# Feed-forward weights loaded and ternarised earlier in the preamble: weight-load order, absolute sums, scales, and the first ternary transposes on PE

A Trainium2 kernel in raw Bass, reviewed for correctness before it was run.

## The reference

~~~python
import numpy as np
import jax
import jax.numpy as jnp
def _softmax(x, axis=-1):
    return jax.nn.softmax(x, axis=axis)
def _gelu(x):
    return jax.nn.gelu(x, approximate=True)
def _silu(x):
    return jax.nn.silu(x)
def _sigmoid(x):
    return jax.nn.sigmoid(x)
def _layernorm(x, axis=-1, eps=1e-05):
    m = jnp.mean(x, axis=axis, keepdims=True)
    v = jnp.var(x, axis=axis, keepdims=True)
    return (x - m) / jnp.sqrt(v + eps)
def _scatter_add(tgt, idx, src, axis=0):
    return tgt.at[idx].add(src)
def _segment_sum(src, seg, n):
    return jax.ops.segment_sum(src, seg, n)
kernel_name = 'mk_seq_postln_d1_jaxref_r8_73e5c8'
def setup_inputs(seed: int=0):
    np.random.seed(seed)
    _w = jnp.asarray
    def _L0_attn_setup():
        import jax, jax.numpy as jnp
        import numpy as np
        B, S, D = (1, 256, 256)
        KV_RANK, Q_RANK = (64, 192)
        H, HKV = (16, 16)
        DR, DN, DV = (64, 128, 128)
        THETA = 10000.0
        def _rope_tables(seq_len, dim):
            inv_freq = 1.0 / THETA ** (jnp.arange(0, dim, 2, dtype=jnp.float32) / dim)
            ang = jnp.arange(seq_len, dtype=jnp.float32)[:, None] * inv_freq[None, :]
            return (jnp.cos(ang), jnp.sin(ang))
        def _apply_rope(t, cos, sin):
            te, to = (t[..., 0::2], t[..., 1::2])
            c, s = (cos[None, :, None, :], sin[None, :, None, :])
            re = te * c - to * s
            ro = te * s + to * c
            return jnp.stack([re, ro], axis=-1).reshape(t.shape)
        key = jax.random.key(seed)
        ks = jax.random.split(key, 9)
        w = lambda k, i, o: jax.random.normal(k, (i, o), jnp.float32) * 0.02
        return {'x': jax.random.normal(ks[0], (B, S, D), jnp.float32), 'w_dkv': w(ks[1], D, KV_RANK), 'w_kr': w(ks[2], D, DR), 'w_uk': w(ks[3], KV_RANK, HKV * DN), 'w_uv': w(ks[4], KV_RANK, HKV * DV), 'w_dq': w(ks[5], D, Q_RANK), 'w_qr': w(ks[6], Q_RANK, H * DR), 'w_uq': w(ks[7], Q_RANK, H * DN), 'w_o': w(ks[8], H * DV, D)}
    _L0_attn_in = _L0_attn_setup()
    def _L0_ffn_setup():
        import jax, jax.numpy as jnp
        import numpy as np
        D_MODEL = 256
        HIDDEN = int(2 * D_MODEL * 4 / 3)
        def ternary_quant(w):
            s = jnp.mean(jnp.abs(w))
            q = jnp.clip(jnp.round(w / s), -1.0, 1.0) * s
            return w + jax.lax.stop_gradient(q - w)
        key = jax.random.key(seed)
        k0, k1, k2, k3 = jax.random.split(key, 4)
        x = jax.random.normal(k0, (4, 512, D_MODEL), dtype=jnp.float32)
        std_in = 1.0 / np.sqrt(D_MODEL)
        std_h = 1.0 / np.sqrt(HIDDEN)
        w1 = jax.random.uniform(k1, (HIDDEN, D_MODEL), jnp.float32, -std_in, std_in)
        w3 = jax.random.uniform(k2, (HIDDEN, D_MODEL), jnp.float32, -std_in, std_in)
        w2 = jax.random.uniform(k3, (D_MODEL, HIDDEN), jnp.float32, -std_h, std_h)
        return {'x': x, 'w1': w1, 'w3': w3, 'w2': w2}
    _L0_ffn_in = _L0_ffn_setup()
    _d = {'L0_attn_x': _L0_attn_in['x'], 'L0_attn_w_dkv': _L0_attn_in['w_dkv'], 'L0_attn_w_kr': _L0_attn_in['w_kr'], 'L0_attn_w_uk': _L0_attn_in['w_uk'], 'L0_attn_w_uv': _L0_attn_in['w_uv'], 'L0_attn_w_dq': _L0_attn_in['w_dq'], 'L0_attn_w_qr': _L0_attn_in['w_qr'], 'L0_attn_w_uq': _L0_attn_in['w_uq'], 'L0_attn_w_o': _L0_attn_in['w_o'], 'L0_ffn_w1': _L0_ffn_in['w1'], 'L0_ffn_w3': _L0_ffn_in['w3'], 'L0_ffn_w2': _L0_ffn_in['w2']}
    _x0 = _d['L0_attn_x']
    _d['L0_attn_x'] = jax.random.normal(jax.random.fold_in(jax.random.key(seed), 1), (2, 1024, 256), dtype=_x0.dtype)
    del _x0
    return _d
def reference(L0_attn_x, L0_attn_w_dkv, L0_attn_w_kr, L0_attn_w_uk, L0_attn_w_uv, L0_attn_w_dq, L0_attn_w_qr, L0_attn_w_uq, L0_attn_w_o, L0_ffn_w1, L0_ffn_w3, L0_ffn_w2):
    def _L0_attn_ref(x, w_dkv, w_kr, w_uk, w_uv, w_dq, w_qr, w_uq, w_o):
        import jax, jax.numpy as jnp
        import numpy as np
        B, S, D = (1, 256, 256)
        KV_RANK, Q_RANK = (64, 192)
        H, HKV = (16, 16)
        DR, DN, DV = (64, 128, 128)
        THETA = 10000.0
        def _rope_tables(seq_len, dim):
            inv_freq = 1.0 / THETA ** (jnp.arange(0, dim, 2, dtype=jnp.float32) / dim)
            ang = jnp.arange(seq_len, dtype=jnp.float32)[:, None] * inv_freq[None, :]
            return (jnp.cos(ang), jnp.sin(ang))
        def _apply_rope(t, cos, sin):
            te, to = (t[..., 0::2], t[..., 1::2])
            c, s = (cos[None, :, None, :], sin[None, :, None, :])
            re = te * c - to * s
            ro = te * s + to * c
            return jnp.stack([re, ro], axis=-1).reshape(t.shape)
        b, s, d = x.shape
        cos, sin = _rope_tables(s, DR)
        c_kv = x @ w_dkv
        c_q = x @ w_dq
        k_r = _apply_rope((x @ w_kr).reshape(b, s, 1, DR), cos, sin)
        k_r = jnp.broadcast_to(k_r, (b, s, HKV, DR))
        k_n = (c_kv @ w_uk).reshape(b, s, HKV, DN)
        k = jnp.concatenate([k_r, k_n], axis=-1)
        q_r = _apply_rope((c_q @ w_qr).reshape(b, s, H, DR), cos, sin)
        q_n = (c_q @ w_uq).reshape(b, s, H, DN)
        q = jnp.concatenate([q_r, q_n], axis=-1)
        v = (c_kv @ w_uv).reshape(b, s, HKV, DV)
        scale = 1.0 / jnp.sqrt(jnp.float32(DR + DN))
        scores = jnp.einsum('bqhd,bkhd->bhqk', q, k) * scale
        attn = jax.nn.softmax(scores, axis=-1)
        out = jnp.einsum('bhqk,bkhd->bqhd', attn, v)
        out = out.reshape(b, s, H * DV)
        return out @ w_o
    def _L0_ffn_ref(x, w1, w3, w2):
        import jax, jax.numpy as jnp
        import numpy as np
        D_MODEL = 256
        HIDDEN = int(2 * D_MODEL * 4 / 3)
        def ternary_quant(w):
            s = jnp.mean(jnp.abs(w))
            q = jnp.clip(jnp.round(w / s), -1.0, 1.0) * s
            return w + jax.lax.stop_gradient(q - w)
        w1q = ternary_quant(w1)
        w3q = ternary_quant(w3)
        w2q = ternary_quant(w2)
        h1 = jnp.einsum('bsd,hd->bsh', x, w1q)
        h3 = jnp.einsum('bsd,hd->bsh', x, w3q)
        g = jax.nn.silu(h1) * h3
        return jnp.einsum('bsh,dh->bsd', g, w2q)
    x = L0_attn_x
    x = _layernorm(x + _L0_attn_ref(x, L0_attn_w_dkv, L0_attn_w_kr, L0_attn_w_uk, L0_attn_w_uv, L0_attn_w_dq, L0_attn_w_qr, L0_attn_w_uq, L0_attn_w_o), axis=-1)
    x = _layernorm(x + _L0_ffn_ref(x, L0_ffn_w1, L0_ffn_w3, L0_ffn_w2), axis=-1)
    return x
_drawn_inputs = setup_inputs
def setup_inputs(seed=0):
    import zlib
    import numpy as np
    out = dict(_drawn_inputs(seed))
    spreads = {}
    factors = {'L0_attn_w_dkv': 8.0,
     'L0_attn_w_kr': 8.0,
     'L0_attn_w_uk': 8.0,
     'L0_attn_w_uv': 8.0,
     'L0_attn_w_dq': 8.0,
     'L0_attn_w_qr': 8.0,
     'L0_attn_w_uq': 8.0,
     'L0_attn_w_o': 8.0}
    for name, (base, spread) in spreads.items():
        noise = np.random.default_rng([zlib.crc32(name.encode()), seed]).standard_normal(out[name].shape)
        drawn = base * np.exp(spread * noise) if base else spread * noise
        out[name] = jnp.asarray(drawn.astype(out[name].dtype))
    for name, factor in factors.items():
        out[name] = (out[name] * factor).astype(out[name].dtype)
    return out
~~~

## The kernel before

This version passed the check below.

Parts that the change does not touch are left out, as marked.

~~~python
import math
from contextlib import ExitStack
import numpy as np
import concourse.bass as bass
from concourse import mybir
B, S, D = 2, 1024, 256
H, DR, DN, DV = 16, 64, 128, 128
KVR, QR = 64, 192
HID = 682
THETA = 10000.0
EPS = 1e-5
P = 128
QT = S // P
KT = S // P
KC = D // P
PAIRS = H // 2
HALF = S // 2
GROUPS = 4
HT = -(-HID // P)
LAST = HID - (HT - 1) * P
W = 3 * HT * D
PROB_UP = 2.0 ** 14
VAL_UP = 2.0 ** 8
TILES = 4 * 4
EXP0, PT0, LO0, PV0, OUT0, ROW0, Y0, STORED0, READ0 = 2, 4, 2, 1, 1, 1, 2, 1, 1
def rope_tables():
# ... lines 27 to 30 left out
    return np.ascontiguousarray(np.tile(cos, (4, 1))), np.ascontiguousarray(np.tile(sin, (4, 1)))
def build(nc, x, w_dkv, w_kr, w_uk, w_uv, w_dq, w_qr, w_uq, w_o, w1, w3, w2, cos, sin, out):
    F = mybir.dt.float32
    R = mybir.dt.float32r
    F16 = mybir.dt.float16
    I32 = mybir.dt.int32
    ALU = mybir.AluOpType
    ACT = mybir.ActivationFunctionType
    AX = mybir.AxisListType
    SCALE = 1.0 / math.sqrt(DR + DN)
# ... lines 41 to 43 left out
    ternary = nc.dram_tensor("ternary", [P, W], F, kind="Internal").ap()
    wvo_low = nc.dram_tensor("wvo_low", [P, PAIRS * D], F, kind="Internal").ap()
    ctx = ExitStack()
    with ctx:
        def sem(name):
            return ctx.enter_context(nc.semaphore(name))
        def sb(stack, name, shape, dt):
            return stack.enter_context(nc.sbuf_tensor(name, shape, dt))
# ... lines 52 to 93 left out
        PT_BYTES = KT * S * 2
        (res1,), AT = lay(WORK_AT, ("res1", [P, 4, D], F))
        assert AT <= SHARED_AT + 2 * PT_BYTES
        (xr, res0, x1a), _ = lay(
            SHARED_AT + 3 * PT_BYTES, ("xr", [P, QT, D], F), ("res0", [P, 4, D], F), ("x1a", [P, 4, D], F))
        (x1b, x1T_hi0, x1T_lo0), AT = lay(
            SHARED_AT + 2 * PT_BYTES, ("x1b", [P, 4, D], F), ("x1T_hi0", [P, KC, HALF], R),
            ("x1T_lo0", [P, KC, HALF], R))
        assert AT <= SHARED_AT + 3 * PT_BYTES
        def tok(halves, t):
            return halves[t // 4][:, t % 4, :]
        xr_h, res, x1 = (xr[:, 0:4, :], xr[:, 4:8, :]), (res0, res1), (x1a, x1b)
        act = QO[:, 0, :].rearrange("p (t q) -> p t q", t=2)
        gate = QO[:, 2, :].rearrange("p (t q) -> p t q", t=2)
        (x1T_hi1,), _ = lay(QO_AT + 4 * S, ("x1T_hi1", [P, KC, HALF], R))
        (x1T_lo1,), _ = lay(QO_AT + 3 * 4 * S, ("x1T_lo1", [P, KC, HALF], R))
        (g_hi, g_lo), AT = lay(QO_AT + 4 * 4 * S, ("g_hi", [P, HT, HALF], R), ("g_lo", [P, HT, HALF], R))
        assert AT <= QO_AT + 14 * 4 * S
        yo = tuple(QO[:, 14 + h, :].rearrange("p (t d) -> p t d", d=D) for h in range(2))
        x1T_hi, x1T_lo = (x1T_hi0, x1T_hi1), (x1T_lo0, x1T_lo1)
        (wuq_a, wuq_b, wuk, wuv, wo, wqr), AT = lay(
            QO_AT, ("wuq_a", [P, H * DN], F), ("wuq_b", [QR - P, H * DN], F), ("wuk", [KVR, H * DN], F),
            ("wuv", [KVR, H * DV], F), ("wo", [P, H, D], F), ("wqr", [P, 2, H * DR], F))
        (ones, asum), AT = lay(AT, ("ones", [P, P], F), ("asum", [P, 4], F))
        assert AT <= HEAD_AT
        (tern,), AT = lay(HEAD_AT, ("tern", [P, W], R))
        (below,), AT = lay(AT, ("below", [P, HT * D], F))
        assert AT <= SHARED_AT
        (w13, w2n, wT, AT_sb), _ = lay(
            WORK_AT, ("w13", [P, 2, HT, D], F), ("w2n", [P, KC, HT * P], F), ("wT", [P, 2, QR + 2 * KVR], F),
            ("AT", [P, 2, 2, P], F))
        ff = (w13[:, 0, :, :].rearrange("p t d -> p (t d)"), w13[:, 1, :, :].rearrange("p t d -> p (t d)"),
              w2n[:, :, :].rearrange("p t h -> p (t h)"))
        assert top[0] <= 4 * arena.shape[1], (top[0], 4 * arena.shape[1])
        Sa = ctx.enter_context(nc.psum_tensor("Sa", [P, S], F))
        Sb = ctx.enter_context(nc.psum_tensor("Sb", [P, S], F))
        Ta = ctx.enter_context(nc.psum_tensor("Ta", [P, HALF], F))
        Tb = ctx.enter_context(nc.psum_tensor("Tb", [P, HALF], F))
        Oa = ctx.enter_context(nc.psum_tensor("Oa", [P, HALF], F))
        Ob = ctx.enter_context(nc.psum_tensor("Ob", [P, HALF], F))
        SS, TS, OS = (Sa, Sb), (Ta, Tb), (Oa, Ob)
        SQ = (Sa[:, 0:HALF], Sa[:, HALF:S], Sb[:, 0:HALF], Sb[:, HALF:S])
        Y_BANKS = (SQ[2], SQ[3], SQ[2], SQ[3], SQ[2], SQ[3], Ta[:, :], Tb[:, :])
        FF = (SQ[2], SQ[3], Ta[:, :], Tb[:, :])
        held = sem("held")
        const_ready = sem("const_ready")
        w_qk_in = (sem("w_qk_in0"), sem("w_qk_in1"))
        w_o_in = tuple(sem(f"w_o_in{i}") for i in range(4))
        w_uv_in = sem("w_uv_in")
        w_qr_in, w_ff_in = sem("w_qr_in"), sem("w_ff_in")
        pad_ready = sem("pad_ready")
        wt_ps, wt_sb = sem("wt_ps"), sem("wt_sb")
        prod_ps, at_sb, back_ps = sem("prod_ps"), sem("at_sb"), sem("back_ps")
        wvo_hid, wvo_sb, wvo_out = sem("wvo_hid"), sem("wvo_sb"), sem("wvo_out")
        prod_hi, prod_lo = sem("prod_hi"), sem("prod_lo")
        qr_hi, qr_lo = sem("qr_hi"), sem("qr_lo")
        ff_sum, abs_done, ff_mean, ff_step = sem("ff_sum"), sem("abs_done"), sem("ff_mean"), sem("ff_step")
        ff_tern, ff_ps, ff_sb, ff_out = sem("ff_tern"), sem("ff_ps"), sem("ff_sb"), sem("ff_out")
        proj_in = sem("proj_in")
        w_small = sem("w_small")
        xT_ps, xT_sb = sem("xT_ps"), sem("xT_sb")
        kv_ps, cqa_ps, cqb_ps = sem("kv_ps"), sem("cqa_ps"), sem("cqb_ps")
        k_lat, k_step, k_hi = sem("k_lat"), sem("k_step"), sem("k_hi")
        v_ps, v_hi = sem("v_ps"), sem("v_hi")
        cq_hid, cq_lod = sem("cq_hid"), sem("cq_lod")
        q_ps, rope_mul, rope_sum, lat_out = sem("q_ps"), sem("rope_mul"), sem("rope_sum"), sem("lat_out")
        turned_out = (sem("even_out"), sem("odd_out"))
        q_split_hi, q_split_lo = sem("q_split_hi"), sem("q_split_lo")
        scores_ready, max_ready, exp_done = sem("scores_ready"), sem("max_ready"), sem("exp_done")
        pt_ps, pt_hi, pt_lo = sem("pt_ps"), sem("pt_hi"), sem("pt_lo")
        pv_done, rden_ready, row_ps, row_ready = sem("pv_done"), sem("rden_ready"), sem("row_ps"), sem("row_ready")
        wide_ready = sem("wide_ready")
        out_ready, out_hi, out_lo = sem("out_ready"), sem("out_hi"), sem("out_lo")
        wvo_in = sem("wvo_in")
        xr_in, tt_in = sem("xr_in"), sem("tt_in")
        att_ps, att_res, ln_step, ln_pow = sem("att_ps"), sem("att_res"), sem("ln_step"), sem("ln_pow")
        x1_ready, x1T_ps, x1T_hid, x1T_lod = sem("x1_ready"), sem("x1T_ps"), sem("x1T_hid"), sem("x1T_lod")
        h_ps, silu_done, gate_done = sem("h_ps"), sem("silu_done"), sem("gate_done")
        ghi_done, glo_done, y_ps, y_res = sem("ghi_done"), sem("glo_done"), sem("y_ps"), sem("y_res")
        y_ready, y_out, y_stored = sem("y_ready"), sem("y_out"), sem("y_stored")
        y_read = sem("y_read")
        block = ctx.enter_context(nc.Block())
        def hold(eng, s, value):
            eng.wait_ge(s, value)
            eng.sem_inc(held, 1)
        @block.sync
        def _(sp):
            def absorbed_weights(part, heads):
                cols = slice(heads[0] * DN, heads[1] * DN)
                sp.dma_start(wuq_a[:, cols], w_uq[0:P, cols]).then_inc(w_qk_in[part], 16)
                sp.dma_start(wuq_b[:, cols], w_uq[P:QR, cols]).then_inc(w_qk_in[part], 16)
                if part:
                    sp.dma_start(wuk[:, cols], w_uk[:, cols]).then_inc(w_qk_in[part], 16)
                    sp.dma_start(wuv[:, cols], w_uv[:, cols]).then_inc(w_qk_in[part], 16)
            def output_weights(part):
                heads = slice(4 * part, 4 * part + 4)
                sp.dma_start(wo[:, heads, :], wo_v[:, heads, :]).then_inc(w_o_in[part], 16)
            absorbed_weights(0, (0, 4))
            output_weights(0)
            absorbed_weights(1, (4, H))
            output_weights(1)
            output_weights(2)
            sp.wait_ge(pad_ready, 3)
            for i, w in enumerate((w1, w3)):
                sp.dma_start(w13[:, i, 0:HT - 1, :],
                             w[0:(HT - 1) * P, :].rearrange("(t p) d -> p t d", p=P)).then_inc(w_ff_in, 16)
                sp.dma_start(w13[0:LAST, i, HT - 1, :], w[(HT - 1) * P:HID, :]).then_inc(w_ff_in, 16)
            sp.dma_start(w2n[:, :, 0:HID], w2.rearrange("(t p) h -> p t h", p=P)).then_inc(w_ff_in, 16)
            output_weights(3)
            sp.dma_start(wqr[:, 0, :], w_qr[0:P, :]).then_inc(w_qr_in, 16)
            sp.dma_start(wqr[0:64, 1, :], w_qr[P:QR, :]).then_inc(w_qr_in, 16)
            sp.dma_start(wqr[64:128, 1, :], w_qr[P:QR, :]).then_inc(w_qr_in, 16)
            with sp.Fori(0, B) as b:
                sp.wait_ge(pv_done, b * 2 * PAIRS + PV0)
                sp.dma_start(xq[:, :, :], x_v[b]).then_inc(proj_in, 16)
                for kc in range(KC):
                    rows = slice(kc * P, (kc + 1) * P)
                    sp.dma_start(wkr[:, kc, :], w_kr[rows, :]).then_inc(proj_in, 16)
                    sp.dma_start(wkv[:, kc, DR:P], w_dkv[rows, :]).then_inc(proj_in, 16)
                    sp.dma_start(wdq[:, kc, :], w_dq[rows, 0:P]).then_inc(proj_in, 16)
                    for a in range(2):
                        sp.dma_start(wdq_b[:, kc, a, :], w_dq[rows, P:QR]).then_inc(proj_in, 16)
                sp.dma_start(tcos[:, :], cos).then_inc(proj_in, 16)
                sp.dma_start(tsin[:, :], sin).then_inc(proj_in, 16)
                for g in range(GROUPS):
                    if g == 3:
                        hold(sp, y_stored, b + STORED0)
                    for j in range(2):
                        sp.wait_ge(rope_sum, b * 2 * GROUPS + 2 * g + j + 1)
                        for s in range(4):
                            sp.dma_start(QO[32 * j:32 * j + 32, 4 * g + s, :],
                                         turned[32 * s:32 * s + 32, j, :]).then_inc(turned_out[j], 16)
                hold(sp, scores_ready, b * TILES * PAIRS + TILES * PAIRS)
                sp.wait_ge(wvo_out, 16)
                sp.dma_start(Wvo_lo[:, :, :].rearrange("p j d -> p (j d)").bitcast(F), wvo_low).then_inc(wvo_in, 16)
                sp.wait_ge(pv_done, b * 2 * PAIRS + PV0 + 2 * PAIRS - 1)
                sp.dma_start(xr[:, :, :], x_v[b]).then_inc(xr_in, 16)
                sp.wait_ge(ff_out, 16)
                sp.wait_ge(pt_ps, b * 2 * TILES * PAIRS + 2 * TILES * PAIRS + PT0)
                sp.dma_start(TT[:, :].bitcast(F), ternary).then_inc(tt_in, 16)
        @block.gpsimd
        def _(pool):
            nc.gpsimd.memset(ident[:, :], 0.0).then_inc(const_ready, 1)
            nc.gpsimd.memset(ones[:, :], 1.0).then_inc(const_ready, 1)
            nc.gpsimd.memset(minus_half[:, :], -0.5).then_inc(const_ready, 1)
            pool.wait_ge(const_ready, 3)
            nc.gpsimd.affine_select(out=ident[:, :], in_=ident[:, :], compare_op=ALU.not_equal, fill=1.0, base=0,
                                    pattern=[[-1, P]], channel_multiplier=1).then_inc(const_ready, 1)
            for i in range(2):
                nc.gpsimd.memset(w13[:, i, HT - 1, :], 0.0).then_inc(pad_ready, 1)
            nc.gpsimd.memset(w2n[:, :, HID:HT * P], 0.0).then_inc(pad_ready, 1)
            pool.sem_inc(y_stored, STORED0)
            with pool.Fori(0, B) as b:
                def split_low(tile, pair, a):
                    pool.wait_ge(q_split_hi, pair * 2 + a + 1)
# ... lines 249 to 317 left out
                pool.wait_ge(y_out, b * 32 + 32)
                pool.sem_inc(y_stored, 1)
        @block.scalar
        def _(act_):
            def copy(o, i, scale=1.0):
                return nc.scalar.activation(o, i, ACT.Copy, scale=scale)
            act_.dma_start(wuk[:, 0:4 * DN], w_uk[:, 0:4 * DN]).then_inc(w_uv_in, 16)
            act_.dma_start(wuv[:, 0:4 * DV], w_uv[:, 0:4 * DV]).then_inc(w_uv_in, 16)
            act_.sem_inc(exp_done, EXP0)
            act_.sem_inc(row_ready, ROW0)
            def weights_out(h):
                act_.wait_ge(wt_ps, h + 1)
                if h >= 2:
                    act_.wait_ge(prod_ps, h - 1)
                copy(wT[:, h % 2, :], TS[h % 2][:, 0:QR + 2 * KVR]).then_inc(wt_sb, 1)
            def products_out(j):
                act_.wait_ge(prod_ps, 2 * j + 2)
                if j >= 2:
                    act_.wait_ge(back_ps, j - 1)
                bank = OS[j % 2]
                copy(AT_sb[:, j % 2, 0, :], bank[:, 0:P])
                copy(AT_sb[:, j % 2, 1, :].rearrange("p (c r) -> p c r", c=2),
                     bank[:, P:QR].unsqueeze(1).broadcast_to([P, 2, QR - P])).then_inc(at_sb, 1)
            def product_high(j):
                act_.wait_ge(back_ps, j + 1)
                tile = 4 * (j // 2) + 2 + j % 2
                copy(Wq_hi[:, tile, :, :], SQ[j % 2][:, 0:256].rearrange("p (c m) -> p c m", c=2)).then_inc(prod_hi, 1)
            def absolute_sum(i):
                act_.wait_ge(w_ff_in, 80)
                act_.wait_ge(pad_ready, 3)
                if i == 2:
                    act_.wait_ge(abs_done, 1)
                nc.scalar.activation(below[:, :], ff[i], ACT.Abs, accum_out=asum[:, i:i + 1]).then_inc(abs_done, 1)
            def rotary_high(j, c):
                act_.wait_ge(w_qr_in, 48)
                src = wqr[:, c, :].rearrange("p (g m two) -> p two g m", two=2, m=P)[:, j]
                copy(Wq_hi[:, j::4, c, :], src).then_inc(qr_hi, 1)
            weights_out(0)
            weights_out(1)
            for h in range(H):
                if h % 2:
                    products_out(h // 2)
                elif h:
                    product_high(h // 2 - 1)
                if h + 2 < H:
                    weights_out(h + 2)
                if h in (9, 10):
                    absolute_sum(h - 8)
                if h >= 12:
                    rotary_high((h - 12) // 2, h % 2)
            product_high(PAIRS - 1)
            for n in range(9):
                act_.wait_ge(ff_ps, n + 1)
                copy(tern[:, n * HALF:(n + 1) * HALF], FF[n % 4]).then_inc(ff_sb, 1)
            act_.wait_ge(wvo_sb, PAIRS)
            act_.dma_start(wvo_low, Wvo_lo[:, :, :].rearrange("p j d -> p (j d)").bitcast(F)).then_inc(wvo_out, 16)
            act_.wait_ge(ff_sb, 9)
            act_.dma_start(ternary, tern[:, :].bitcast(F)).then_inc(ff_out, 16)
            with act_.Fori(0, B) as b:
                act_.wait_ge(proj_in, b * 208 + 208)
                copy(wkv[:, :, 0:DR].rearrange("p c (two i) -> p c two i", two=2),
                     wkr[:, :, :].rearrange("p c (i two) -> p c two i", two=2)).then_inc(w_small, 1)
                for n in range(4):
                    act_.wait_ge(xT_ps, b * 4 + n + 1)
                    copy(xT[:, n % 2, n // 2 * HALF:(n // 2 + 1) * HALF], (Oa[:, :], Ob[:, :], SQ[0], SQ[1])[n]).then_inc(xT_sb, 1)
                act_.wait_ge(kv_ps, b + 1)
                copy(Kf[64:128, :], Sa[64:128, :]).then_inc(k_lat, 1)
                act_.wait_ge(cqa_ps, b + 1)
                act_.wait_ge(y_ready, b * 2 + Y0)
                copy(cq_hi[:, :], Sb[:, :], SCALE).then_inc(cq_hid, 1)
                act_.wait_ge(cqb_ps, b + 1)
                for n in range(2):
                    copy(cq_s[:, n * HALF:(n + 1) * HALF], TS[n][:, :], SCALE).then_inc(cq_hid, 1)
                act_.wait_ge(k_lat, b + 1)
                act_.wait_ge(k_step, b * 11 + 4)
                act_.wait_ge(wvo_out, 16)
                copy(K_hi[:, :], Kf[:, :]).then_inc(k_hi, 1)
                act_.wait_ge(v_ps, b + 1)
                copy(V_hi[:, :, :], Oa[:, :].rearrange("p (k c) -> p k c", k=KT)).then_inc(v_hi, 1)
                def split_high(tile, pair, a, free):
                    if free is not None:
                        act_.wait_ge(scores_ready, free)
                    copy(Q_hi[:, a, :], QO[:, tile, :]).then_inc(q_split_hi, 1)
                for g in range(GROUPS):
                    if g == 3:
                        act_.wait_ge(y_stored, b + STORED0)
                    for i in range(2):
                        act_.wait_ge(q_ps, b * 4 * GROUPS + 4 * g + 3 + i)
                        for n in range(2):
                            for a in range(2):
                                bank = (TS, OS)[i][n]
                                copy(QO[64:128, 4 * g + 2 * i + a, n * HALF:(n + 1) * HALF],
                                     bank[64 * a:64 * a + 64, :]).then_inc(lat_out, 1)
                    if g == 1:
# ... lines 412 to 472 left out
                    if t == 1:
                        x1_high(1)
                silu(1, 0)
                silu(1, 1)
                gate_high(1, 0)
                gate_high(1, 1)
                for t in range(2, HT):
                    silu(1, t)
                    gate_high(1, t)
        @block.vector
        def _(dve):
            dve.sem_inc(pt_lo, LO0)
            dve.sem_inc(out_ready, OUT0)
            dve.sem_inc(y_ready, Y0)
            dve.sem_inc(y_read, READ0)
            def product_low(j):
                dve.wait_ge(at_sb, j + 1)
                nc.vector.tensor_copy(Wvo_hi[:, j, :], OS[j % 2][:, 256:512]).then_inc(wvo_hid, 1)
                dve.wait_ge(prod_hi, j + 1)
                tile = 4 * (j // 2) + 2 + j % 2
                nc.vector.tensor_tensor(Wq_lo[:, tile, :, :], SQ[j % 2][:, 0:256].rearrange("p (c m) -> p c m", c=2),
                                        Wq_hi[:, tile, :, :].bitcast(F), ALU.subtract).then_inc(prod_lo, 1)
                dve.wait_ge(wvo_hid, j + 1)
                nc.vector.tensor_tensor(Wvo_lo[:, j, :], OS[j % 2][:, 256:512], Wvo_hi[:, j, :].bitcast(F),
                                        ALU.subtract).then_inc(wvo_sb, 1)
            def ternary_scales():
                dve.wait_ge(ff_mean, 1)
                nc.vector.tensor_scalar(ffs[:, 0:3], Sb[:, 0:3], 1.0 / (HID * D), None, ALU.mult).then_inc(ff_step, 1)
                dve.wait_ge(ff_step, 1)
                nc.vector.tensor_scalar(ffs[:, 3:6], ffs[:, 0:3], 0.5, None, ALU.mult).then_inc(ff_step, 1)
                nc.vector.tensor_tensor(ffs[:, 6:7], ffs[:, 1:2], ffs[:, 2:3], ALU.mult).then_inc(ff_step, 1)
                dve.wait_ge(ff_step, 3)
            def ternary_weight(i):
                if i:
                    dve.wait_ge(ff_tern, i)
                nc.vector.tensor_scalar(below[:, :], ff[i], -1.0, ffs[:, 3 + i:4 + i], ALU.mult, ALU.is_gt).then_inc(ff_step, 1)
                dve.wait_ge(ff_step, 4 + i)
                nc.vector.scalar_tensor_tensor(ff[i], ff[i], ffs[:, 3 + i:4 + i], below[:, :], ALU.is_gt,
                                               ALU.subtract).then_inc(ff_tern, 1)
            for j in range(PAIRS):
                product_low(j)
                if j == 3:
                    dve.wait_ge(w_ff_in, 80)
                    dve.wait_ge(pad_ready, 3)
                    nc.vector.tensor_reduce(asum[:, 0:1], ff[0], AX.X, ALU.add,
                                            apply_absolute_value=True).then_inc(ff_sum, 1)
                if j == 5:
                    ternary_scales()
                if j >= 5:
                    ternary_weight(j - 5)
            for j in range(2):
                for c in range(2):
                    dve.wait_ge(qr_hi, 2 * j + c + 1)
                    src = wqr[:, c, :].rearrange("p (g m two) -> p two g m", two=2, m=P)[:, j]
                    nc.vector.tensor_tensor(Wq_lo[:, j::4, c, :], src, Wq_hi[:, j::4, c, :].bitcast(F),
                                            ALU.subtract).then_inc(qr_lo, 1)
            with dve.Fori(0, B) as b:
                K0 = b * 11
                dve.wait_ge(y_ready, b * 2 + Y0)
                dve.wait_ge(kv_ps, b + 1)
                nc.vector.tensor_tensor(kmul[0:64, 0, :], Sa[0:64, :], tcos[0:64, :], ALU.mult)
                nc.vector.tensor_tensor(kmul[32:64, 1, :], Sa[0:32, :], tsin[0:32, :], ALU.mult).then_inc(k_step, 1)
                nc.vector.tensor_tensor(kmul[0:32, 1, :], Sa[32:64, :], tsin[32:64, :], ALU.mult).then_inc(k_step, 1)
                dve.wait_ge(k_step, K0 + 2)
                nc.vector.tensor_tensor(Kf[0:32, :], kmul[0:32, 0, :], kmul[0:32, 1, :], ALU.subtract).then_inc(k_step, 1)
                nc.vector.tensor_tensor(Kf[32:64, :], kmul[32:64, 0, :], kmul[32:64, 1, :], ALU.add).then_inc(k_step, 1)
                dve.wait_ge(cq_hid, b * 3 + 1)
                nc.vector.scalar_tensor_tensor(cq_lo[:, :], Sb[:, :], SCALE, cq_hi[:, :].bitcast(F), ALU.mult,
                                               ALU.subtract).then_inc(cq_lod, 1)
                dve.wait_ge(cq_hid, b * 3 + 3)
                for n in range(2):
                    low = cq_s[64:128, n * HALF:(n + 1) * HALF]
                    nc.vector.scalar_tensor_tensor(low, TS[n][64:128, :], SCALE, low.bitcast(F), ALU.mult,
                                                   ALU.subtract).then_inc(cq_lod, 1)
                dve.wait_ge(k_lat, b + 1)
                nc.vector.tensor_reduce(vscale[64:128, 0:1], Kf[64:128, :], AX.X, ALU.max,
                                        apply_absolute_value=True).then_inc(k_step, 1)
                dve.wait_ge(k_step, K0 + 5)
                nc.vector.tensor_scalar(vscale[64:128, 1:2], vscale[64:128, 0:1], 1e-30, None, ALU.max).then_inc(k_step, 1)
                dve.wait_ge(k_step, K0 + 6)
                nc.vector.tensor_scalar(vscale[64:128, 0:1].bitcast(I32), vscale[64:128, 1:2].bitcast(I32),
                                        0x7F800000, None, ALU.bitwise_and).then_inc(k_step, 1)
                dve.wait_ge(k_step, K0 + 7)
                nc.vector.reciprocal(vscale[64:128, 2:3], vscale[64:128, 0:1]).then_inc(k_step, 1)
                nc.vector.tensor_scalar(vscale[64:128, 3:4], vscale[64:128, 0:1], 1.0 / (PROB_UP * VAL_UP), None,
                                        ALU.mult).then_inc(k_step, 1)
                dve.wait_ge(k_step, K0 + 9)
                nc.vector.tensor_copy(vscale[0:64, 3:4], vscale[64:128, 3:4])
                nc.vector.tensor_scalar(kmul[64:128, 0, :], Kf[64:128, :], vscale[64:128, 2:3], VAL_UP, ALU.mult,
                                        ALU.mult).then_inc(k_step, 1)
                dve.wait_ge(k_hi, b + 1)
                nc.vector.tensor_tensor(K_lo[:, :], Kf[:, :], K_hi[:, :].bitcast(F), ALU.subtract).then_inc(k_step, 1)
                dve.wait_ge(v_hi, b + 1)
                nc.vector.tensor_tensor(V_lo[:, :, :], Oa[:, :].rearrange("p (k c) -> p k c", k=KT), V_hi[:, :, :],
                                        ALU.subtract).then_inc(cq_lod, 1)
                dve.wait_ge(k_step, K0 + 11)
# ... lines 569 to 647 left out
                    u = b * 2 * HT + HT * h + t
                    dve.wait_ge(silu_done, u + 1)
                    if HT * h + t >= 2:
                        dve.wait_ge(glo_done, u - 1)
                    bank = (Ob[:, :], Sa[:, HALF:S])[t % 2]
                    nc.vector.tensor_tensor(gate[:, t % 2, :], bank, act[:, t % 2, :], ALU.mult).then_inc(gate_done, 1)
                def result_rows(h):
                    for t in range(4 * h, 4 * h + 4):
                        n = A0 + 24 + 3 * t
                        dve.wait_ge(y_ps, b * 8 + t + 1)
                        nc.vector.scalar_tensor_tensor(tok(res, t), Y_BANKS[t][:, 0:D], ffs[:, 6:7],
                                                       tok(x1, t), ALU.mult, ALU.add).then_inc(att_res, 1)
                        dve.wait_ge(att_res, n + 1)
                        statistics(t, n)
                    add_eps(h, A0 + 24 + 12 * h + 12)
                def second_norm(h):
                    dve.wait_ge(ln_pow, b * 4 + 3 + h)
                    for t in range(4 * h, 4 * h + 4):
                        last = nc.vector.tensor_scalar(tok(yo, t), tok(res, t), mv[:, t, 0:1], rstd[:, t:t + 1],
                                                       ALU.subtract, ALU.mult)
                    last.then_inc(y_ready, 1)
                x1_low(0)
                attention_rows(1)
                first_norm(1)
                gate_tile(0, 0)
                gate_tile(0, 1)
                x1_low(1)
                for t in range(2, HT):
                    gate_tile(0, t)
                gate_tile(1, 0)
                gate_tile(1, 1)
                result_rows(0)
                gate_tile(1, 2)
                second_norm(0)
                for t in range(3, HT):
                    gate_tile(1, t)
                result_rows(1)
                dve.sem_inc(y_read, 1)
                second_norm(1)
        @block.tensor
        def _(pe):
            mm = nc.tensor.matmul
            pe.sem_inc(pt_ps, PT0)
            pe.sem_inc(pv_done, PV0)
            pe.wait_ge(const_ready, 4)
            def turn_weights(h):
                if h in (0, 4):
                    pe.wait_ge(w_qk_in[h // 4], 64 if h else 32)
                if h == 0:
                    pe.wait_ge(w_uv_in, 32)
                if h >= 2:
                    pe.wait_ge(wt_sb, h - 1)
                bank, cols = TS[h % 2], slice(h * DN, (h + 1) * DN)
                nc.tensor.transpose(bank[:, 0:128], wuq_a[:, cols], ident[:, :])
                nc.tensor.transpose(bank[:, 128:192], wuq_b[:, cols], ident[0:64, 0:64])
                nc.tensor.transpose(bank[:, 192:256], wuk[:, cols], ident[0:64, 0:64])
                nc.tensor.transpose(bank[:, 256:320], wuv[:, cols], ident[0:64, 0:64]).then_inc(wt_ps, 1)
            def weight_products(h):
                if h % 4 == 0:
                    pe.wait_ge(w_o_in[h // 4], 16)
                pe.wait_ge(wt_sb, h + 1)
                j, a = h // 2, h % 2
                if a == 0 and j >= 2:
                    pe.wait_ge(at_sb, j - 1)
                    pe.wait_ge(wvo_sb, j - 1)
                w, bank = wT[:, a, :], OS[j % 2]
                mm(bank[64 * a:64 * a + 64, 0:QR], w[:, 192:256], w[:, 0:QR], start=True, stop=True)
                mm(bank[64 * a:64 * a + 64, 256:512], w[:, 256:320], wo[:, h, :], start=True, stop=True).then_inc(prod_ps, 1)
            def turn_products(j):
                pe.wait_ge(at_sb, j + 1)
                if j >= 2:
                    pe.wait_ge(prod_lo, j - 1)
                nc.tensor.transpose(SQ[j % 2][:, 0:P], AT_sb[:, j % 2, 0, :], ident[:, :])
                nc.tensor.transpose(SQ[j % 2][:, P:2 * P], AT_sb[:, j % 2, 1, :], ident[:, :]).then_inc(back_ps, 1)
            def turn_ternary(n):
                pe.wait_ge(ff_tern, n // 3 + 1)
                if n >= 4:
                    pe.wait_ge(ff_sb, n - 3)
                for k in range(4):
                    i = 4 * (n % 3) + k
                    if n < 6:
                        src = w13[:, n // 3, i % HT, i // HT * P:i // HT * P + P]
                    else:
                        src = w2n[:, i % KC, i // KC * P:i // KC * P + P]
                    last = nc.tensor.transpose(FF[n % 4][:, k * P:(k + 1) * P], src, ident[:, :])
                last.then_inc(ff_ps, 1)
            turn_weights(0)
            turn_weights(1)
            for h in range(H):
                weight_products(h)
                if h == 12:
                    pe.wait_ge(ff_sum, 1)
                    pe.wait_ge(abs_done, 2)
                    mm(Sb[:, 0:3], ones[:, :], asum[:, 0:3], start=True, stop=True).then_inc(ff_mean, 1)
                if h % 2 == 0 and h:
                    turn_products(h // 2 - 1)
                if h + 2 < H:
                    turn_weights(h + 2)
            turn_products(PAIRS - 1)
            for n in range(9):
                turn_ternary(n)
            pe.wait_ge(ff_sb, 8)
            with pe.Fori(0, B) as b:
                pe.wait_ge(proj_in, b * 208 + 208)
                for n in range(4):
                    for t in range(4):
                        last = nc.tensor.transpose((Oa[:, :], Ob[:, :], SQ[0], SQ[1])[n][:, t * P:(t + 1) * P],
                                                   xq[:, n // 2 * 4 + t, n % 2 * P:n % 2 * P + P], ident[:, :])
                    last.then_inc(xT_ps, 1)
                pe.wait_ge(w_small, b + 1)
                def project(outs, lhs, signal):
                    for n in range(2):
                        if signal is kv_ps:
                            pe.wait_ge(xT_sb, b * 4 + n + 3)
                        for kc in range(KC):
                            last = mm(outs[n], lhs(kc), xT[:, kc, n * HALF:(n + 1) * HALF],
                                      start=(kc == 0), stop=(kc == KC - 1))
                    last.then_inc(signal, 1)
                project((Sa[:, 0:HALF], Sa[:, HALF:S]), lambda kc: wkv[:, kc, :], kv_ps)
                pe.wait_ge(ff_sb, 9)
                pe.wait_ge(y_read, b + READ0)
                project((Sb[:, 0:HALF], Sb[:, HALF:S]), lambda kc: wdq[:, kc, :], cqa_ps)
                project((Ta[:, :], Tb[:, :]), lambda kc: wdq_b[:, kc, :, :], cqb_ps)
                def turn_values():
                    hold(pe, k_step, b * 11 + 10)
                    for k in range(KT):
                        last = nc.tensor.transpose(Oa[:, k * KVR:(k + 1) * KVR], kmul[64:128, 0, k * P:(k + 1) * P],
                                                   ident[64:128, 64:128])
                    last.then_inc(v_ps, 1)
                pe.wait_ge(qr_lo, 4)
                pe.wait_ge(prod_lo, PAIRS)
                for g in range(GROUPS):
                    for j in range(4):
                        if g == 0 and j == 0:
                            pe.wait_ge(k_lat, b + 1)
                            pe.wait_ge(k_step, b * 11 + 2)
                        if g == 0 and j == 2:
                            turn_values()
                        if g == 0 and j == 3:
                            pe.wait_ge(cq_lod, b * 4 + 4)
                        if g >= 1 and j < 2:
                            pe.wait_ge(rope_mul, b * 4 * GROUPS + 4 * g - 2 + 2 * j)
                        if g >= 1 and j >= 2:
                            pe.wait_ge(lat_out, b * 8 * GROUPS + 8 * g - 4 + 4 * (j - 2))
                        outs = ((Sa[:, 0:HALF], Sa[:, HALF:S]), (Sb[:, 0:HALF], Sb[:, HALF:S]),
                                (Ta[:, :], Tb[:, :]), (Oa[:, :], Ob[:, :]))[j]
# ... lines 794 to 944 left out
_INS = ['L0_attn_x', 'L0_attn_w_dkv', 'L0_attn_w_kr', 'L0_attn_w_uk', 'L0_attn_w_uv', 'L0_attn_w_dq',
        'L0_attn_w_qr', 'L0_attn_w_uq', 'L0_attn_w_o', 'L0_ffn_w1', 'L0_ffn_w3', 'L0_ffn_w2']
def kernel(**inputs):
# ... lines 948 to 953 left out
    for name, a in given:
        a = np.ascontiguousarray(a)
        arrays[name] = a
        args.append(nc.dram_tensor(name, a.shape, mybir.dt.from_np(a.dtype), kind="ExternalInput").ap())
    args.append(nc.dram_tensor("out_dram", (B, S, D), mybir.dt.float32, kind="ExternalOutput").ap())
# ... lines 959 to 962 left out
~~~

## The change

The preamble turns the attention weights into absorbed products and quantises the feed-forward weights to ternary. This version splits the attention weight load into three parts so that `w1`, `w3` and `w2` arrive before heads 8 to 15. The absolute sums, the mean matmul and the three `ternary_weight` steps each move forward by a few head slots. The first two `turn_ternary` groups are slotted into heads 14 and 15, into the idle `Sb` banks, so that less ternary work is left after the head loop.

~~~diff
--- before.py
+++ after.py
@@ -136,9 +136,9 @@
         Y_BANKS = (SQ[2], SQ[3], SQ[2], SQ[3], SQ[2], SQ[3], Ta[:, :], Tb[:, :])
         FF = (SQ[2], SQ[3], Ta[:, :], Tb[:, :])
         held = sem("held")
         const_ready = sem("const_ready")
-        w_qk_in = (sem("w_qk_in0"), sem("w_qk_in1"))
+        w_qk_in = tuple(sem(f"w_qk_in{i}") for i in range(3))
         w_o_in = tuple(sem(f"w_o_in{i}") for i in range(4))
         w_uv_in = sem("w_uv_in")
         w_qr_in, w_ff_in = sem("w_qr_in"), sem("w_ff_in")
         pad_ready = sem("pad_ready")
@@ -189,17 +189,18 @@
                 heads = slice(4 * part, 4 * part + 4)
                 sp.dma_start(wo[:, heads, :], wo_v[:, heads, :]).then_inc(w_o_in[part], 16)
             absorbed_weights(0, (0, 4))
             output_weights(0)
-            absorbed_weights(1, (4, H))
+            absorbed_weights(1, (4, 8))
             output_weights(1)
-            output_weights(2)
             sp.wait_ge(pad_ready, 3)
             for i, w in enumerate((w1, w3)):
                 sp.dma_start(w13[:, i, 0:HT - 1, :],
                              w[0:(HT - 1) * P, :].rearrange("(t p) d -> p t d", p=P)).then_inc(w_ff_in, 16)
                 sp.dma_start(w13[0:LAST, i, HT - 1, :], w[(HT - 1) * P:HID, :]).then_inc(w_ff_in, 16)
             sp.dma_start(w2n[:, :, 0:HID], w2.rearrange("(t p) h -> p t h", p=P)).then_inc(w_ff_in, 16)
+            absorbed_weights(2, (8, H))
+            output_weights(2)
             output_weights(3)
             sp.dma_start(wqr[:, 0, :], w_qr[0:P, :]).then_inc(w_qr_in, 16)
             sp.dma_start(wqr[0:64, 1, :], w_qr[P:QR, :]).then_inc(w_qr_in, 16)
             sp.dma_start(wqr[64:128, 1, :], w_qr[P:QR, :]).then_inc(w_qr_in, 16)
@@ -360,10 +361,10 @@
                 elif h:
                     product_high(h // 2 - 1)
                 if h + 2 < H:
                     weights_out(h + 2)
-                if h in (9, 10):
-                    absolute_sum(h - 8)
+                if h in (6, 7):
+                    absolute_sum(h - 5)
                 if h >= 12:
                     rotary_high((h - 12) // 2, h % 2)
             product_high(PAIRS - 1)
             for n in range(9):
@@ -515,12 +516,12 @@
                     dve.wait_ge(w_ff_in, 80)
                     dve.wait_ge(pad_ready, 3)
                     nc.vector.tensor_reduce(asum[:, 0:1], ff[0], AX.X, ALU.add,
                                             apply_absolute_value=True).then_inc(ff_sum, 1)
-                if j == 5:
+                if j == 4:
                     ternary_scales()
-                if j >= 5:
-                    ternary_weight(j - 5)
+                if 4 <= j < 7:
+                    ternary_weight(j - 4)
             for j in range(2):
                 for c in range(2):
                     dve.wait_ge(qr_hi, 2 * j + c + 1)
                     src = wqr[:, c, :].rearrange("p (g m two) -> p two g m", two=2, m=P)[:, j]
@@ -690,9 +691,9 @@
             pe.sem_inc(pt_ps, PT0)
             pe.sem_inc(pv_done, PV0)
             pe.wait_ge(const_ready, 4)
             def turn_weights(h):
-                if h in (0, 4):
+                if h in (0, 4, 8):
                     pe.wait_ge(w_qk_in[h // 4], 64 if h else 32)
                 if h == 0:
                     pe.wait_ge(w_uv_in, 32)
                 if h >= 2:
@@ -734,18 +735,20 @@
             turn_weights(0)
             turn_weights(1)
             for h in range(H):
                 weight_products(h)
-                if h == 12:
+                if h == 9:
                     pe.wait_ge(ff_sum, 1)
                     pe.wait_ge(abs_done, 2)
                     mm(Sb[:, 0:3], ones[:, :], asum[:, 0:3], start=True, stop=True).then_inc(ff_mean, 1)
                 if h % 2 == 0 and h:
                     turn_products(h // 2 - 1)
                 if h + 2 < H:
                     turn_weights(h + 2)
+                if h >= 14:
+                    turn_ternary(h - 14)
             turn_products(PAIRS - 1)
-            for n in range(9):
+            for n in range(2, 9):
                 turn_ternary(n)
             pe.wait_ge(ff_sb, 8)
             with pe.Fori(0, B) as b:
                 pe.wait_ge(proj_in, b * 208 + 208)
~~~

## The check

The check is the build for the chip, then a run in the instruction-level simulator with its race detector on. The run must end, and the outputs must be finite and agree with the reference within bounds. The ways it can end:

A. it passes
B. a data race: two accesses to the same memory (SBUF, PSUM or DRAM) that nothing orders, a PSUM bank conflict among them
C. a semaphore race: a wait that different increments can meet, or an increment or clear that is not ordered with a wait and can change what the wait sees
D. deadlock or hang: instructions wait on each other for ever, whether the build finds the cycle, the simulator stops, or the run times out
E. NaN or inf turns up in an output or on the way
F. wrong values: finite, but they differ from the reference by more than the check allows
G. a read of memory that was never written or still holds another tile's data, or an access out of bounds
H. the build refuses the kernel: no space, an operand or instruction that the hardware rules do not allow, or a check of the builder such as low-precision accumulation
I. the chip stops the program with an error

## The review, before the run

**Weight loads.** `absorbed_weights(1, (4, 8))` and `absorbed_weights(2, (8, H))` each make four DMAs, 64 counts on their own semaphore. `turn_weights` waits 64 at h = 4 and h = 8, and 32 at h = 0. `w_o_in[0..3]` are still each loaded once. The column ranges are disjoint and complete, so this is safe.

**Deadlock.**
- PE at h = 9 waits `ff_sum` 1 and `abs_done` 2.
- `abs_done` comes from ACT at h = 6 and 7. There `weights_out(8)` and `weights_out(9)` are issued before each `absolute_sum`.
- `ff_sum` comes from DVE after `product_low(3)`. That needs `prod_hi` 4 (ACT h = 8), which needs `back_ps` 4 (PE h = 8). All of these precede PE's wait.
- DVE at j = 4 needs `turn_products(4)` (PE h = 10) and `ff_mean` (PE h = 9).
- `turn_ternary(0)` at h = 14 needs only `ff_tern` 1. There is no cycle.

**`below`, `asum`, `ff[i]`.** DVE overwrites `below` and `ff[i]` only after `ff_mean`, which PE signals after `abs_done` 2 and `ff_sum` 1. The `ff_step` counts (3, then 4 + i) are unchanged. Safe.

**`Sb`.** `turn_ternary(0)` overwrites the mean in `Sb[:, 0:3]`. DVE has read it before `ff_tern` 1, so this is ordered. `turn_ternary(1)` uses `SQ[3]`, which is idle. Groups 2 and 3 use `Ta` and `Tb` after `wt_sb` 15 and 16. Safe.

**`Ob` and `SQ[1]` at the entry to the batch loop.** This place deserves the least trust. `product_low(7)` on DVE reads `OS[1][:, 256:512]` (`Ob`) twice and `SQ[1][:, 0:256]` once. On trip 0, PE transposes x into `(Oa[:, :], Ob[:, :], SQ[0], SQ[1])[n]`, so n = 1 and n = 3 overwrite those banks.

Before the change, `ternary_weight(2)` ran at j = 7, after `product_low(7)`. PE's wait `pe.wait_ge(ff_tern, n // 3 + 1)` with n = 6 asked for 3. It therefore also showed that DVE had finished with `Ob` and `SQ[1]`.

Now `if 4 <= j < 7: ternary_weight(j - 4)` signals the third `ff_tern` at j = 6. A count of 3 covers only `product_low(6)`, so `Oa` and `SQ[0]` stay protected and `Ob` and `SQ[1]` do not.

Every other possible edge into PE before those transposes:
- `wvo_sb`: PE waits for at most j - 1 = 6.
- `prod_lo`: `turn_products(7)` waits for 6. `pe.wait_ge(prod_lo, PAIRS)` comes only after the projections.
- `ff_sb` 8: ACT's copies follow `product_high(7)`, but ACT reaches `act_.wait_ge(wvo_sb, PAIRS)` only after all nine copies.
- `proj_in` 208: thirteen SP DMAs. On trip 0 SP waits only for `pv_done` 1, which PE itself posts at its start.
- `w_small`: this would carry ACT's `wvo_sb` wait, but PE waits for it after all four transpose groups.

None of these includes `product_low(7)`. Its reads and PE's writes to two PSUM banks are unordered. The bytes overlap: the transposes cover all 512 columns of each bank. The Trainium skill's PSUM page says PE writing a bank × quadrant while VectorE reads it is a collision that the hardware does not arbitrate.

In practice DVE will probably finish first, because PE still has transposes and ACT copies to get through and x must arrive. Values may well come out right. An ordering-based race detector should still report the pair.

**Numerics, shapes, uninitialised reads.** The arithmetic and operands are unchanged. The pads are still zeroed before `w_ff_in` and `pad_ready` are consumed. One extra semaphore is harmless.

A 0.10, B 0.83, C 0.02, D 0.02, E 0.005, F 0.01, G 0.005, H 0.005, I 0.005

Forecast: B

## The result

The version failed with a data race.

~~~text
PsumBankConflict: PSUM bank conflict (core 0): PE WRITE(Ob) and the earlier DVE READ(Ob) both use PSUM bank 7, partitions 0-31, and nothing orders them: the earlier instruction is DVE instruction #34 and engine PE is only synchronized with DVE instructions through #31. Two engines may not access one 2048-byte PSUM bank within the same 32-partition quadrant at the same time, reads included and whether or not their bytes overlap (here partitions 0-127 on DVE and 0-127 on PE): the bank is one single-ported RAM per partition and the hardware does not arbitrate. On trn2 the NEFF runs to completion and NRT reports TRAINIUM_NC_ERROR_TYPE_PSUM_COLLISION (NRT_EXEC_COMPLETED_WITH_ERR, code 1004), a colliding read can return corrupted data and a colliding Activation or DVE write is mostly dropped; measured for every pairing of a PE write, an Activation read or write and a DVE read or write in one block, clean across quadrants and across banks. Order the two with a semaphore wait, or put them on different banks. (neuron-cc's scheduler fences such pairs, in a pass concourse does not run; Tile serializes the accesses to each PSUM bank.)
Prior Instruction I-1928 : DVE TensorTensor wait:S[wvo_hid]>=8 out=[dt.float32r@Wvo_lo_69_set+1792:[[2048, 128], [1, 256]]] in=[dt.float32@Ob_set+256:[[512, 128], [1, 256]], dt.float32@Wvo_hi_52_set+1792:[[2048, 128], [1, 256]]] op=AluOpType.subtract  update:S[wvo_sb]++1
Current Instruction I-3421 :  PE Matmult out=[dt.float32@Ob_set:[[512, 128], [1, 128]]] in=[dt.float32@ident_49_set:[[128, 128], [1, 128]], dt.float32@xq_78_set+128:[[2048, 128], [1, 128]]] start_tensor_calc=True stop_tensor_calc=True is_transpose=True tile_size=(128, 128) tile_position=(0, 0) 
~~~

## The repair

A later version passed the same check. Against the failing version:

~~~diff
--- before.py
+++ after.py
@@ -744,18 +744,20 @@
                     turn_products(h // 2 - 1)
                 if h + 2 < H:
                     turn_weights(h + 2)
                 if h >= 14:
                     turn_ternary(h - 14)
             turn_products(PAIRS - 1)
             for n in range(2, 9):
                 turn_ternary(n)
             pe.wait_ge(ff_sb, 8)
+            pe.wait_ge(wvo_sb, PAIRS)
+            pe.wait_ge(prod_lo, PAIRS)
             with pe.Fori(0, B) as b:
                 pe.wait_ge(proj_in, b * 208 + 208)
                 for n in range(4):
                     for t in range(4):
                         last = nc.tensor.transpose((Oa[:, :], Ob[:, :], SQ[0], SQ[1])[n][:, t * P:(t + 1) * P],
                                                    xq[:, n // 2 * 4 + t, n % 2 * P:n % 2 * P + P], ident[:, :])
                     last.then_inc(xT_ps, 1)
                 pe.wait_ge(w_small, b + 1)
                 def project(outs, lhs, signal):
@@ -772,19 +774,18 @@
                 project((Sb[:, 0:HALF], Sb[:, HALF:S]), lambda kc: wdq[:, kc, :], cqa_ps)
                 project((Ta[:, :], Tb[:, :]), lambda kc: wdq_b[:, kc, :, :], cqb_ps)
                 def turn_values():
                     hold(pe, k_step, b * 11 + 10)
                     for k in range(KT):
                         last = nc.tensor.transpose(Oa[:, k * KVR:(k + 1) * KVR], kmul[64:128, 0, k * P:(k + 1) * P],
                                                    ident[64:128, 64:128])
                     last.then_inc(v_ps, 1)
                 pe.wait_ge(qr_lo, 4)
-                pe.wait_ge(prod_lo, PAIRS)
                 for g in range(GROUPS):
                     for j in range(4):
                         if g == 0 and j == 0:
                             pe.wait_ge(k_lat, b + 1)
                             pe.wait_ge(k_step, b * 11 + 2)
                         if g == 0 and j == 2:
                             turn_values()
                         if g == 0 and j == 3:
                             pe.wait_ge(cq_lod, b * 4 + 4)
~~~

## Which parts matter

Each of these was run through the same check:

- only the part of the repair at lines 753 to 753 (from `with pe.Fori(0, B) as b:`) of the failing version: passed the check
- only the part of the repair at lines 781 to 781 (from `pe.wait_ge(prod_lo, PAIRS)`) of the failing version: failed with a data race, as before

## Why

**The fault.** The diff replaces `if j >= 5:` with `if 4 <= j < 7:`, so DVE now runs `ternary_weight(2)` after `product_low(6)` instead of after `product_low(7)`. The third `ff_tern` increment moves with it. That increment was doing a second job: it was the only edge by which PE knew, before the batch loop, that DVE had finished with `Ob` and `SQ[1]`.

PE takes that edge in `turn_ternary`, at `pe.wait_ge(ff_tern, n // 3 + 1)`. From n = 6 on it waits for 3. In the version before, a count of 3 came after every read in `product_low(7)`. Now it comes after `product_low(6)` only.

**The tool's numbers, counted out.** Number DVE's preamble compute instructions from 1, leaving out waits and `sem_inc`.

| Step | Instructions |
|---|---|
| `product_low(0)` to `product_low(3)` | 1–12 |
| `tensor_reduce` | 13 |
| `product_low(4)` | 14–16 |
| `ternary_scales` | 17–19 |
| `ternary_weight(0)` | 20–21 |
| `product_low(5)` | 22–24 |
| `ternary_weight(1)` | 25–26 |
| `product_low(6)` | 27–29 |
| `ternary_weight(2)` | 30–31 |
| `product_low(7)` | 32–34 |

The message says PE "is only synchronized with DVE instructions through #31". That is the third `ff_tern` increment. Instruction #34 is the subtract into `Wvo_lo` that reads `OS[1]`, which is `Ob`. The printed offset `Wvo_lo_69_set+1792` is 7 × 256, pair 7, and the printed wait is `S[wvo_hid]>=8`.

The PE instruction is a transpose of `xq_78_set+128` into `Ob_set`. That is n = 1, t = 0 of the transposes that open the batch loop, on the first trip.

No other wait of PE before that point covers #32 to #34. `weight_products` reaches only `wvo_sb` 6, and `turn_products(7)` only `prod_lo` 6. ACT can post `ff_sb` 8 without waiting for `product_low(7)`. PE's `pe.wait_ge(qr_lo, 4)` and `pe.wait_ge(prod_lo, PAIRS)` stand after the projections. `proj_in` and the initial `pv_done` carry nothing from DVE.

By the same reasoning the n = 3 transposes into `SQ[1]` race with #33. The tool reported only the `Ob` pair.

**The repair.** Two waits are added before `with pe.Fori(0, B) as b:`, namely `pe.wait_ge(wvo_sb, PAIRS)` and `pe.wait_ge(prod_lo, PAIRS)`. That part alone passed the check. It is a cure: `wvo_sb` 8 is posted by the last read of `Ob` in `product_low(7)`, and `prod_lo` 8 by the read of `SQ[1]`. PE cannot start the batch loop's writes to either bank before DVE has finished these reads.

Removing the later `pe.wait_ge(prod_lo, PAIRS)` has nothing to do with the cure. Alone it failed with a data race, as before. It is a tidy-up: the same wait now stands earlier, so it still precedes everything that followed the removed one.

**Not settled.** Neither added wait was run without the other. `wvo_sb` 8 is posted after `prod_lo` 8 on the same DVE queue, so it may suffice alone (not run). No run shows whether the two accesses overlapped in time.

## On a chip

It could do harm: the Trainium skill's PSUM page says that a TensorE write and a VectorE read of one bank and quadrant at the same time raise `PSUM_COLLISION`, end the run with status 1004 and can give the reader wrong data, which for the reported pair would go into `Wvo_lo`. A late enough DVE would also read transposed x instead of the product, by the code alone. Whether the two meet in time on a chip is not shown, since PE still has ternary transposes and the wait for `proj_in` ahead of it.

## The review in hindsight

The forecast was right, and so were the cause and the place. The deciding step was to ask what the third `ff_tern` had ordered besides the ternary data: "A count of 3 covers only `product_low(6)`, so `Oa` and `SQ[0]` stay protected and `Ob` and `SQ[1]` do not." The review then went through `wvo_sb`, `prod_lo`, `ff_sb`, `proj_in` and `w_small` and found none that covers `product_low(7)` before the transposes. Its list left out some waits PE passes earlier, such as `at_sb`, `wt_sb` and `ff_sum`, which do not cover it either. The tool's "through #31" against #34 is the same statement in instruction numbers.

It also separated the likely timing ("In practice DVE will probably finish first") from the missing order, and let the missing order decide. It argued that the bytes overlap, which is true but not needed: the tool message says the conflict holds "whether or not their bytes overlap".

## What to carry to other kernels

When work that signals a semaphore is moved earlier in an engine's queue, list everything that stood before the signal and now stands after it. A wait on that semaphore may have been the only order for buffers it is not named after. Then look at the next phase's first access to each PSUM bank and find a wait whose count covers the last access to that bank by each other engine. A wait that comes after that first access, as `prod_lo` did here, does not help.
